# A change to a kernel

A Trainium2 kernel in raw Bass. Each change is traced through the code before it is run; then its result is given, and at the end why.

## The inputs

From the reference program:

~~~python
kernel_name = 'mk_gnn_preln_d1_gnn_r8_0f360e'
_drawn_inputs = setup_inputs
def setup_inputs(seed: int=0):
    np.random.seed(seed)
    _w = jnp.asarray
    def _rec_inputs():
        import jax
        import jax.numpy as jnp
        _gk = jax.random.key(seed)
        x = -0.0009044 + 1 * jax.random.normal(jax.random.fold_in(_gk, 1), (12500, 16), jnp.float32)
        src = jax.random.randint(jax.random.fold_in(_gk, 2), (400000,), 0, 12500, jnp.int32)
        dst = jnp.minimum((12500 * jax.random.uniform(jax.random.fold_in(_gk, 3), (400000,)) ** 2.0).astype(jnp.int32), 99999)
        _o = jnp.argsort(dst, stable=True)
        src = src[_o]
        dst = dst[_o]
        edge_attr_64 = -2.32664e-05 + 0.999985 * jax.random.normal(jax.random.fold_in(_gk, 12), (400000, 64), jnp.float32)
        edge_weight1 = jax.random.uniform(jax.random.fold_in(_gk, 13), (400000, 1), jnp.float32, 0.0, 1)
        return (x, src, dst, edge_attr_64, edge_weight1)
    x, src, dst, edge_attr_64, edge_weight1 = _rec_inputs()
    def _L0_gnn_setup():
        import jax, jax.numpy as jnp
        import numpy as np
        N_NODES = 12500
        N_EDGES = 800000
        H = 16
        RF_DIM = 64
        key = jax.random.key(seed)
        ks = jax.random.split(key, 7)
        feat = jax.random.normal(ks[0], (N_NODES, H), dtype=jnp.float32)
        review_feat = jax.random.normal(ks[1], (N_EDGES, RF_DIM), dtype=jnp.float32)
        edge_w = jax.random.uniform(ks[2], (N_EDGES, 1), dtype=jnp.float32)
        src_idx = jax.random.randint(ks[3], (N_EDGES,), 0, N_NODES, dtype=jnp.int32)
        dst_idx = jax.random.randint(ks[4], (N_EDGES,), 0, N_NODES, dtype=jnp.int32)
        b1 = float(np.sqrt(6.0 / (H + H)))
        W_node = jax.random.uniform(ks[5], (H, H), minval=-b1, maxval=b1, dtype=jnp.float32)
        b2 = float(np.sqrt(6.0 / (H + RF_DIM)))
        W_review = jax.random.uniform(ks[6], (H, RF_DIM), minval=-b2, maxval=b2, dtype=jnp.float32)
        return {'feat': feat, 'review_feat': review_feat, 'edge_w': edge_w, 'src_idx': src_idx, 'dst_idx': dst_idx, 'W_node': W_node, 'W_review': W_review}
    _L0_gnn_all = _L0_gnn_setup()
    _L0_gnn_in = {k: v for k, v in _L0_gnn_all.items() if k in ('W_node', 'W_review')}
    del _L0_gnn_all
    return {'x': x, 'src': src, 'dst': dst, 'edge_attr_64': edge_attr_64, 'edge_weight1': edge_weight1, 'L0_gnn_W_node': _L0_gnn_in['W_node'], 'L0_gnn_W_review': _L0_gnn_in['W_review']}
def setup_inputs(seed=0):
    import zlib
    import numpy as np
    out = dict(_drawn_inputs(seed))
    spreads = {}
    factors = {}
    for name, (base, spread) in spreads.items():
        noise = np.random.default_rng([zlib.crc32(name.encode()), seed]).standard_normal(out[name].shape)
        drawn = base * np.exp(spread * noise) if base else spread * noise
        out[name] = jnp.asarray(drawn.astype(out[name].dtype))
    for name, factor in factors.items():
        out[name] = (out[name] * factor).astype(out[name].dtype)
    return out
~~~

## The kernel

This version passes the check below. Parts that the changes do not touch are left out, as marked.

~~~python
from contextlib import ExitStack
import concourse.bass as bass
from concourse import mybir
ALU = mybir.AluOpType
ACT = mybir.ActivationFunctionType
AX = mybir.AxisListType
F32 = mybir.dt.float32
I32 = mybir.dt.int32
F16 = mybir.dt.float16
U8 = mybir.dt.uint8
P = 128
J = 5
GROUP = J * P
WINDOW = 64
EPS = 1e-5
# ... lines 16 to 23 stand in the diff
LOW = NA * P
STEPS = 16
RANKS = P // STEPS
WIDTH = (4, 6, 7, 7, 7, 8, 8, 8, 8, 8, 8, 8, 7, 7, 6, 5)
BACK = (12.0, 10.0, 12.0, 13.0, 12.0, 14.5, 15.0, 15.5, 16.25, 17.5, 17.0, 16.5, 15.0, 16.0, 14.0, 13.0)
WIDEST = 8
COPIES = [sum(w > WIDEST // 2 for w in WIDTH[:x]) for x in range(STEPS + 1)]
# ... lines 31 to 36 stand in the diff
START = [start_of(j) for j in range(P)]
BLOCKS = STEPS // 2
COLS = 2 * RANKS
HOT = COLS * LISTS + 4
# ... lines 41 to 58 stand in the diff
    src: bass.AP,
    dst: bass.AP,
    edge_attr: bass.AP,
# ... lines 62 to 65 left out
):
    N, H = x.shape
    E, R = edge_attr.shape
    F = R + H
    FS = R + 2 * H
    C = LISTS
    NP = N // C
    TILES = E // P
    NG = TILES // J
    NQ = GATHERED * GROUPS
    NSG = SORTED * GROUPS
# ... lines 77 to 83 stand in the diff
    BLOCK = 32
    QB = NPAD // (4 * BLOCK)
    ROUNDS = 7
    RB = QB // ROUNDS
    LAST = (N - 3 * QB * BLOCK) // BLOCK
    REST_ROWS = N - (3 * QB + LAST) * BLOCK
    assert QB == ROUNDS * RB and 0 < REST_ROWS and QB - RB < LAST < QB
    def by_blocks(dram, sbuf, low, high):
# ... lines 92 to 96 left out
        if high == QB:
            yield (dram[N - REST_ROWS:N, :], sbuf[3 * BLOCK:3 * BLOCK + REST_ROWS, LAST, :])
    with ExitStack() as ctx:
        def sb(name, shape, dt=F32):
            return ctx.enter_context(nc.sbuf_tensor(name, shape, dt))
        def sem(name):
            return ctx.enter_context(nc.semaphore(name))
        acc_raw = sb("acc", [P, N + WINDOW])
        acc = acc_raw[0:FS, :]
        base_row = acc_raw[FS:FS + 1, 0:NG].bitcast(I32)
        rel_t = sb("rel_t", [P, TILES])
# ... lines 108 to 115 stand in the diff
        low_all = sb("low_all", [P, 2, HOT], F16)
        big = sb("big", [P, 2 * NA * HOT // 2 + P * H])
        masked = sb("masked", [C, RANKS, FOLD, H])
        hot = big[:, 0:NA * HOT].bitcast(F16).rearrange("p (k a n) -> p k a n", k=2, a=NA)
        found_h = big[0:C, NA * HOT:NA * HOT + P * H].rearrange("p (j f) -> p j f", f=H)
# ... lines 121 to 126 left out
        beyond = big[0:C, NA * HOT:NA * HOT + SORTED * P].rearrange("p (u j) -> p u j", j=P)
        x_blocks = big[:, at:at + QB * H].rearrange("p (k f) -> p k f", f=H)
        out_sb = big[:, at + QB * H:at + 2 * QB * H].rearrange("p (k f) -> p k f", f=H)
# ... lines 130 to 137 stand in the diff
        mid = sb("mid", [P, RS * J * (FS + WINDOW + WINDOW // 2)])
        vals_s = mid[:, 0:RS * J * FS].rearrange("p (s j f) -> p s j f", s=RS, f=FS)
        sel_s = mid[:, RS * J * FS:RS * J * (FS + WINDOW)].rearrange("p (s j w) -> p s j w", s=RS, w=WINDOW)
        hit_s = mid[:, RS * J * (FS + WINDOW):].bitcast(F16).rearrange("p (s j w) -> p s j w", s=RS, w=WINDOW)
        x_sb = mid[0:C, 0:NP * H].rearrange("p (i f) -> p i f", f=H)
        xc = mid[0:C, NP * H:2 * NP * H].rearrange("p (i f) -> p i f", f=H)
        sq = mid[0:C, 2 * NP * H:3 * NP * H].rearrange("p (i f) -> p i f", f=H)
# ... lines 145 to 152 stand in the diff
        iota_i = sel_p[:, 0, 0:2, :].rearrange("p j w -> p (j w)").bitcast(I32)
        back_row = sel_p[:, 0, 2:4, :].rearrange("p j w -> p (j w)")
        start_row = sel_p[:, 3, 0:2, :].rearrange("p j w -> p (j w)")
        stat = sel_p[0:C, 1:3].rearrange("p s j w -> p (s j w)")[:, 0:4 * NP].rearrange("p (k i) -> p k i", k=4)
        iota = sb("iota", [P, P])
        edge_no = sb("edge_no", [P, P], F16)
        own_i = sb("own_i", [P, NA], I32)
        own = sb("own", [P, NA])
        digit = sb("digit", [P, WIDEST], F16)
        width_row = sb("width_row", [P, P])
        top_row = sb("top_row", [P, P])
        zeros = sb("zeros", [P, H])
        ones = sb("ones", [P, P])
        w_rows = sb("w_rows", [H, FS])
        w_cols = sb("w_cols", [FS, BLOCK])
        span = sb("span", [C, 3, J])
        reach = sb("reach", [1, 4])
        reach_i = sb("reach_i", [1, 1], I32)
        over = sb("over", [P, 2])
        turn = sb("turn", [P, 8])
# ... lines 173 to 176 left out
        found = [ctx.enter_context(nc.psum_tensor(f"found{i}", [P, 2 * BANK], F32)) for i in range(2)]
# ... lines 178 to 186 left out
        digits_made = sem("digits_made")
# ... lines 188 to 214 left out
        begun_sp, begun_pool, begun_act, begun_dve, begun_pe = [sem(f"begun_{e}") for e in ("sp", "pool", "act", "dve", "pe")]
# ... lines 216 to 230 left out
        perm_in = sem("perm_in")
        unsorted = sem("unsorted")
        h_placed = sem("h_placed")
        ea_s = [sem(f"ea_s{s}") for s in range(RS)]
        ea_p = [sem(f"ea_p{s}") for s in range(RP)]
        h_in = [sem(f"h_in{s}") for s in range(RP)]
        hit_s_in = sem("hit_s_in")
        hit_p_in = sem("hit_p_in")
        sel_s_in = sem("sel_s_in")
        sel_p_in = sem("sel_p_in")
        summed_s = sem("summed_s")
        summed_p = sem("summed_p")
        acc_step = sem("acc_step")
# ... lines 244 to 262 left out
        HALF_F = H // 2
        def groups_ahead(x):
            return SUMS[x + 2] if x + 2 < STEPS else SUMS[x + 2 - STEPS]
        def groups_unsorted(x):
            return SUMS[x + 1] if x + 1 < STEPS else []
        def seg_p(x):
            return seg[x % 2][0:F, 0:WINDOW]
        def seg_s(g):
            x = step_of(g)
            n = 1 + g - SUMS[x][0]
            return seg[x % 2][0:FS, n * WINDOW:(n + 1) * WINDOW]
        def edge_of(g):
# ... lines 275 to 280 stand in the diff
        @block.sync
        def _(sp):
# ... lines 283 to 285 left out
            sp.dma_start(src_place[:, GATHERED:, :], src_tiles[:, GATHERED:, :]).then_inc(src_in, 16)
            sp.dma_start(src_place[:, 0:GATHERED, :], src_tiles[:, 0:GATHERED, :]).then_inc(rest_in, 16)
# ... lines 288 to 293 left out
            for i in range(2):
                sp.dma_start(h_ext[i * NPAD + N:(i + 1) * NPAD, :], zeros[0:NPAD - N, :]).then_inc(h_second, 16)
            sp.dma_start(low_dram[:, SORTED * P * LISTS:], zeros[0:1, 0:2].bitcast(F16)).then_inc(low_stored, 16)
            sp.wait_ge(h_done, 1)
            sp.dma_start(h_ext[0:N, :].rearrange("(p i) f -> p i f", p=C), xc).then_inc(h_stored, 16)
            sp.dma_start(h_ext[NPAD:NPAD + N, :].rearrange("(p i) f -> p i f", p=C), xc).then_inc(h_second, 16)
# ... lines 300 to 302 left out
            def load_low(u, b, slot):
                nc.sync.dma_start(low_all[:, slot, :], low_dram[:, bass.ds(u * (P * LISTS) + b * (COLS * LISTS), HOT)].to_broadcast([P, HOT])
                             ).then_inc(low_in[slot], 16)
            def load_s(u, g):
                rows = edge_attr[bass.ds((u + GATHERED) * (LISTS * P) + g * GROUP, GROUP), :]
                sp.dma_start(vals_s[:, g % RS, :, 0:R], rows.rearrange("(j e) f -> e j f", j=J)).then_inc(ea_s[g % RS], 16)
            def load_p(q, slot):
                rows = edge_attr[bass.ds(q * GROUP, GROUP), :]
                sp.dma_start(vals_p[:, slot, :, 0:R], rows.rearrange("(j e) f -> e j f", j=J)).then_inc(ea_p[slot], 16)
            end = sp.alloc_register("end_sp")
            sp.reg_mov(end, 1 << 20)
            with sp.Fori(0, end) as ps:
                sp.wait_ge(pass_open, ps + 1)
                sp.sem_inc(begun_sp, 1)
                roll = sp.value_load(turn_i[0:1, 0:1], min_val=0, max_val=ROUNDS_SRC - 1)
                sp.dma_start(h_rows.rearrange("p (k f) -> p k f", f=H),
                             h_ext[bass.ds(roll * (SHIFT * P), NPAD), :].rearrange("(k p) f -> p k f", p=P)).then_inc(h_back, 16)
                for q in range(RP):
                    load_p(q, q)
                sp.wait_ge(digits_made, 2)
                for g in range(RS):
                    load_s(0, g)
                def low_ahead(u, x, next_u):
                    b = x // 2
                    sp.wait_ge(hot_in, ps * (SORTED * BLOCKS) + u * BLOCKS + b + 1)
                    sp.sem_inc(begun_sp, 1)
                    if b + 2 < BLOCKS:
                        load_low(u, b + 2, b % 2)
                    else:
                        load_low(next_u, b + 2 - BLOCKS, b % 2)
# ... lines 333 to 339 stand in the diff
                    if g + RS < GROUPS:
                        load_s(u, g + RS)
                    else:
                        load_s(u + 1, g + RS - GROUPS)
# ... lines 344 to 364 stand in the diff
                sp.wait_ge(reach_done, ps + 1)
                sp.sem_inc(begun_sp, 1)
                sp.reg_load(end, reach_i[0:1, 0:1])
            loops = passes_on(sp)
            ahead = sp.snap(loops * (SORTED * BLOCKS // 2 * 16) + 16)
            sp.wait_ge(low_in[0], ahead)
# ... lines 371 to 376 stand in the diff
                for dram, place in by_blocks(out, out_sb, low_round * RB, high_round * RB):
                    sp.dma_start(dram, place).then_inc(out_stored, 16)
# ... lines 379 to 381 left out
        def _(pool):
# ... lines 383 to 390 left out
            nc.gpsimd.iota(iota_i, pattern=[[1, P]], base=0, channel_multiplier=0).then_inc(rows_made, 1)
            nc.gpsimd.iota(own_i[:], pattern=[[P, NA]], base=0, channel_multiplier=1)
            for x in range(STEPS):
                nc.gpsimd.memset(width_row[:, x * RANKS:(x + 1) * RANKS], float(WIDTH[x]))
# ... lines 395 to 401 left out
            nc.gpsimd.memset(acc, 0.0).then_inc(acc_step, 1)
# ... lines 403 to 406 left out
            with pool.Fori(0, end) as ps:
                pool.wait_ge(pass_open, ps + 1)
                pool.wait_ge(h_back, ps * 16 + 16)
                pool.sem_inc(begun_pool, 1)
                nc.gpsimd.tensor_copy(table[:, 0].rearrange("p k f -> p (k f)"), h_rows).then_inc(top_done, 1)
                pool.wait_ge(top_done, ps + 1)
                pool.sem_inc(begun_pool, 1)
                nc.gpsimd.tensor_tensor(table[:, 1].rearrange("p k f -> p (k f)"), h_rows,
                                        table[:, 0].rearrange("p k f -> p (k f)"), ALU.subtract).then_inc(table_done, 1)
                for q in range(NQ):
                    if q >= RP:
                        pool.wait_ge(summed_p, ps * NQ + (q - RP + 1))
                        pool.sem_inc(begun_pool, 1)
                    for j in range(J):
# ... lines 421 to 423 left out
                        ).then_inc(h_in[q % RP], 16)
                pool.wait_ge(reach_done, ps + 1)
                pool.sem_inc(begun_pool, 1)
                pool.reg_load(end, reach_i[0:1, 0:1])
        @block.scalar
        def _(act):
            act.wait_ge(src_in, 16)
            nc.scalar.copy(src_f[:, GATHERED * P:], src_i[:, GATHERED * P:]).then_inc(src_float, 1)
# ... lines 432 to 434 left out
            nc.scalar.copy(src_f[:, 0:GATHERED * P], src_i[:, 0:GATHERED * P]).then_inc(src_float, 1)
# ... lines 436 to 446 left out
            nc.scalar.copy(w_cols[:, 0:H], turn_bank[FIRST_W % 4][0:FS, 0:H]).then_inc(placed, 1)
# ... lines 448 to 460 left out
            for b in range(2):
                nc.scalar.dma_start(low_all[:, b, :], low_dram[:, b * COLS * LISTS:b * COLS * LISTS + HOT].to_broadcast([P, HOT])
# ... lines 463 to 472 left out
            with act.Fori(0, end) as ps:
                def weigh(sel, hit, tile):
                    for j in range(J):
                        last = nc.scalar.activation(sel[:, j, :], hit[:, j, :], ACT.Copy, scale=wgt_t[:, bass.ds(tile + j, 1)])
# ... lines 477 to 483 stand in the diff
                def place_h(u, g):
                    act.wait_ge(unsorted, ps * NSG + u * GROUPS + SUMS[step_of(g)][-1] + 1)
                    nc.scalar.copy(vals_s[:, g % RS, :, R:FS],
                                   edge_of(g).rearrange("p (q f) -> p q f", f=2 * H)).then_inc(h_placed, 1)
                def round_ranks(u):
                    for i in range(2):
                        act.wait_ge(ranks_turned, ps * (2 * SORTED) + u * 2 + i + 1)
# ... lines 491 to 500 stand in the diff
                round_ranks(0)
                with act.Fori(0, SORTED - 1) as t:
# ... lines 503 to 517 stand in the diff
                act.wait_ge(reach_done, ps + 1)
                act.sem_inc(begun_act, 1)
                act.reg_load(end, reach_i[0:1, 0:1])
        @block.vector
        def _(dve):
# ... lines 523 to 527 left out
            dve.sem_inc(pass_open, 1)
            dve.wait_ge(x_in, 16)
            link(nc.vector.tensor_reduce(stat[:, 0, :], x_sb, AX.X, ALU.add))
            link(nc.vector.tensor_scalar(stat[:, 1, :], stat[:, 0, :], 1.0 / H, None, ALU.mult))
            link(nc.vector.tensor_tensor(xc, x_sb, stat[:, 1, :].unsqueeze(2).to_broadcast([C, NP, H]), ALU.subtract))
            link(nc.vector.tensor_tensor(sq, xc, xc, ALU.mult))
            link(nc.vector.tensor_reduce(stat[:, 0, :], sq, AX.X, ALU.add))
            nc.vector.tensor_scalar(stat[:, 1, :], stat[:, 0, :], 1.0 / H, EPS, ALU.mult, ALU.add).then_inc(var_done, 1)
# ... lines 536 to 543 left out
            nc.vector.scalar_tensor_tensor(out=xc, in0=xc, scalar=0.0,
                                           in1=stat[:, 3, :].unsqueeze(2).to_broadcast([C, NP, H]),
                                           op0=ALU.max, op1=ALU.mult).then_inc(h_done, 1)
# ... lines 547 to 564 left out
            nc.vector.tensor_scalar(w_rows[:, R:FS], w_rows[:, R:FS], 1.0 / SCALE, None, ALU.mult).then_inc(w_scaled, 1)
# ... lines 566 to 569 left out
            link(nc.vector.tensor_scalar(start_row, start_row, ROUNDER, None, ALU.add))
            link(nc.vector.tensor_scalar(start_row, start_row, ROUNDER, None, ALU.subtract))
            link(nc.vector.tensor_scalar(top_row[:], width_row[:], float(-NA), float(CHUNKS), ALU.mult, ALU.add))
            link(nc.vector.tensor_tensor(start_row, start_row, top_row[:], ALU.min))
            link(nc.vector.tensor_scalar(start_row, start_row, float(P), None, ALU.mult))
            dve.wait_ge(turned, FIRST_W)
            link(nc.vector.tensor_scalar(node, key_a, 1.0 / P, 0.5 / P - 0.5, ALU.mult, ALU.add))
            link(nc.vector.tensor_scalar(node, node, ROUNDER, None, ALU.add))
            link(nc.vector.tensor_scalar(node, node, ROUNDER, None, ALU.subtract))
            nc.vector.scalar_tensor_tensor(out=key_b, in0=node, scalar=float(-P), in1=key_a, op0=ALU.mult, op1=ALU.add).then_inc(pos_done, 1)
# ... lines 580 to 583 left out
            link(nc.vector.tensor_scalar(temp, node, 0.0, float(NPAD), ALU.is_lt, ALU.mult))
            link(nc.vector.tensor_tensor(node, node, temp, ALU.add))
            link(nc.vector.tensor_scalar(temp, node, 1.0 / LOW, 0.5 / LOW - 0.5, ALU.mult, ALU.add))
            link(nc.vector.tensor_scalar(temp, temp, ROUNDER, None, ALU.add))
# ... lines 588 to 596 stand in the diff
            by_group = dst_f.rearrange("c (s e) -> c s e", s=J)
            link(nc.vector.tensor_reduce(span[:, 0, :], by_group, AX.X, ALU.min))
            link(nc.vector.tensor_reduce(span[:, 2, :], by_group, AX.X, ALU.max))
            nc.vector.tensor_tensor(span[:, 1, :], span[:, 2, :], span[:, 0, :], ALU.subtract).then_inc(span_done, 1)
            nc.vector.tensor_tensor(by_group, by_group, span[:, 0, :].unsqueeze(2).to_broadcast([C, J, GROUP]),
# ... lines 602 to 604 left out
            dve.wait_ge(digits_made, 2)
            dve.wait_ge(placed, FIRST_REL)
            dve.wait_ge(low_in[0], 16)
            for a in range(NA):
                last = hot_column(0, a)
            last.then_inc(hot_in, 1)
# ... lines 611 to 613 left out
            link(nc.vector.tensor_scalar(reach[:, 1:2], reach[:, 0:1], 1.0 / WINDOW, 0.5 / WINDOW - 0.5, ALU.mult, ALU.add))
# ... lines 615 to 620 left out
            with dve.Fori(0, end) as ps:
# ... lines 622 to 631 left out
                def mark(u):
                    nc.vector.tensor_tensor(mask[:], digit_now[:, bass.ds(u, 1), :].rearrange("p o j -> p (o j)").unsqueeze(1).to_broadcast([C, WIDEST, P]),
                                            digit[0:C, :].unsqueeze(2).to_broadcast([C, WIDEST, P]), ALU.is_equal).then_inc(mask_in, 1)
# ... lines 635 to 638 left out
                def mask_low(u, x):
                    before = ps * (SORTED * STEPS) + u * STEPS + x
                    dve.wait_ge(found_in, before + 1)
                    if x == 0:
                        dve.wait_ge(mask_in, ps * SORTED + u + 1)
                    dve.wait_ge(chosen, before)
                    nc.vector.tensor_tensor(masked[:], rows_of(x, 0, FOLD), masks_of(x, 0, FOLD), ALU.mult).then_inc(masked_low, 1)
                def copy_high(u, x):
# ... lines 647 to 649 left out
                    dve.sem_inc(begun_dve, 1)
                    nc.vector.copy_predicated(masked[:, :, 0:WIDTH[x] - FOLD, :], masks_of(x, FOLD, WIDTH[x]), rows_of(x, FOLD, WIDTH[x])).then_inc(masked_in, 1)
                def fold_four(u, x):
# ... lines 653 to 656 left out
                    nc.vector.tensor_tensor(masked[:, :, 0:2, :], masked[:, :, 0:2, :], masked[:, :, 2:4, :], ALU.add).then_inc(folded, 1)
                def fold_two(u, x):
                    dve.wait_ge(folded, ps * (SORTED * STEPS) + u * STEPS + (x + 1))
                    nc.vector.tensor_tensor(found_h[:, x * RANKS:(x + 1) * RANKS, :], masked[:, :, 0, :], masked[:, :, 1, :], ALU.add).then_inc(chosen, 1)
                def find_hits(hit, tile):
# ... lines 662 to 668 stand in the diff
                    pairs = pos_t[:, bass.ds(u, 1), g * J:(g + 1) * J, :].rearrange("p o q i -> p (o q) i")
                    nc.vector.tensor_tensor(perm[:, g % RS].rearrange("p q (e i) -> p q e i", i=2),
                                            edge_no[:].rearrange("p (e i) -> p e i", i=2).unsqueeze(1).to_broadcast([P, J, P // 2, 2]),
                                            pairs.unsqueeze(2).to_broadcast([P, J, P // 2, 2]),
                                            ALU.is_equal).then_inc(perm_in, 1)
                def add_p(q, x, before):
                    base = dve.value_load(base_row[0:1, bass.ds(q, 1)], min_val=0, max_val=N)
                    dve.wait_ge(summed_p, ps * NQ + q + 1)
                    dve.wait_ge(acc_step, before)
                    window = acc[0:F, bass.ds(base, WINDOW)]
                    nc.vector.scalar_tensor_tensor(out=window, in0=seg_p(x),
                                                   scalar=count_p[0:F, 0:1], in1=window, op0=ALU.mult, op1=ALU.add).then_inc(acc_step, 1)
                def add_s(u, g, before):
                    base = dve.value_load(base_row[0:1, bass.ds(u * GROUPS + (NQ + g), 1)], min_val=0, max_val=N)
                    dve.wait_ge(summed_s, ps * NSG + u * GROUPS + SUMS[step_of(g)][-1] + 1)
                    dve.wait_ge(acc_step, before)
                    window = acc[:, bass.ds(base, WINDOW)]
                    nc.vector.scalar_tensor_tensor(out=window, in0=seg_s(g),
                                                   scalar=count_s[0:FS, 0:1], in1=window, op0=ALU.mult, op1=ALU.add).then_inc(acc_step, 1)
                def split_ranks(u):
                    for i in range(2):
                        dve.wait_ge(ranks_turned, ps * (2 * SORTED) + u * 2 + i + 1)
                        dve.wait_ge(rank_top, ps * (2 * SORTED) + u * 2 + i + 1)
                        fs = slice(i * HALF_F, (i + 1) * HALF_F)
                        nc.vector.tensor_tensor(by_rank[:, 1, fs, :],
# ... lines 694 to 701 stand in the diff
                        mask_low(0, step - 1)
                        copy_high(0, step - 1)
# ... lines 704 to 732 stand in the diff
                    mark(u)
                    for step in range(STEPS):
# ... lines 735 to 742 left out
                            fold_two(u, step - 1)
                        for g in groups_unsorted((step + 1) % STEPS):
# ... lines 745 to 751 stand in the diff
                            hits_s(t if step + 2 < STEPS else t + 1, g)
                    mask_low(u, STEPS - 1)
                    copy_high(u, STEPS - 1)
                    fold_four(u, STEPS - 1)
                    fold_two(u, STEPS - 1)
                    add_of_p(STEPS - 1)
# ... lines 758 to 764 stand in the diff
                    nxt[0] += 1
                    ins.then_inc(next_step, 1)
                    dve.wait_ge(next_step, ps * NEXT + nxt[0])
                    dve.sem_inc(begun_dve, 1)
                for step in range(STEPS + 1):
                    if step + 1 < STEPS:
                        for g in groups_unsorted(step + 1):
                            make_perm(u, g)
                    if step == 0:
                        nc.vector.tensor_tensor(beyond, digit0[:], width_row[0:C, :].unsqueeze(1).to_broadcast([C, SORTED, P]), ALU.is_ge
                                                ).then_inc(next_step, 1)
                    if step == 1:
                        dve.wait_ge(next_step, ps * NEXT + 1)
                        nc.vector.tensor_reduce(over[0:C, 0:1], beyond.rearrange("p u j -> p (u j)"), AX.X, ALU.max).then_inc(over_found, 1)
                    if step == 4:
                        dve.wait_ge(over_all, ps + 1)
                        after(nc.vector.tensor_scalar(turn[:, 1:2], found[0][:, 0:1], 1.0, float(ROUNDS_SRC - 1), ALU.min, ALU.mult))
                        after(nc.vector.tensor_scalar(turn[:, 1:2], turn[:, 1:2], 1.0, None, ALU.add))
                        after(nc.vector.tensor_tensor(reach[:, 2:3], reach[:, 1:2], turn[0:1, 1:2], ALU.mult))
                        nc.vector.tensor_copy(reach_i[:], reach[:, 2:3]).then_inc(reach_done, 1)
                    if step == 5:
                        after(nc.vector.tensor_scalar(turn[:, 0:1], turn[:, 0:1], 1.0, None, ALU.add))
                        after(nc.vector.tensor_tensor(turn[:, 2:3], turn[:, 0:1], turn[:, 1:2], ALU.is_lt))
                        after(nc.vector.tensor_tensor(turn[:, 0:1], turn[:, 0:1], turn[:, 2:3], ALU.mult))
                        after(nc.vector.tensor_scalar(turn[:, 3:4], turn[:, 2:3], float(-WINDOW), float(WINDOW), ALU.mult, ALU.add))
# ... lines 790 to 797 stand in the diff
                    if step == 8:
                        after(nc.vector.tensor_tensor(beyond, digit_now[:], top_row[0:C, :].unsqueeze(1).to_broadcast([C, SORTED, P]), ALU.is_lt))
                    if step == 9:
                        after(nc.vector.scalar_tensor_tensor(out=digit_now[:], in0=beyond, scalar=100.0, in1=digit_now[:], op0=ALU.mult, op1=ALU.add))
                    if step:
# ... lines 803 to 814 stand in the diff
                    if step == STEPS - 2:
                        dve.wait_ge(hit_s_in, ps * NSG + NSG)
                        dve.wait_ge(hit_p_in, ps * NQ + NQ)
                        after(nc.vector.tensor_scalar(rel_t[:], rel_t[:], turn[:, 3:4], None, ALU.subtract))
                dve.wait_ge(acc_step, ps * NG + NG + 1)
                after(nc.vector.tensor_copy(count_p[:], turn[:, 6:7]))
                after(nc.vector.tensor_tensor(count_s[:], turn[:, 6:7], h_only[:], ALU.max))
                after(nc.vector.tensor_scalar(base_row, base_row, turn[FS:FS + 1, 3:4], float(N), ALU.add, ALU.min))
                assert nxt[0] == NEXT, nxt
                dve.wait_ge(x_again, ps * (16 * 5) + 16 * 5)
                dve.sem_inc(pass_open, 1)
                dve.wait_ge(reach_done, ps + 1)
                dve.sem_inc(begun_dve, 1)
                dve.reg_load(end, reach_i[0:1, 0:1])
            for r in range(ROUNDS):
# ... lines 830 to 836 left out
                nc.vector.tensor_tensor(out_sb[:, blocks, :], back[:, :, 0:H], x_blocks[:, blocks, :],
                                        ALU.add).then_inc(out_done, 1)
        @block.tensor
        def _(pe):
            pe.wait_ge(ident_done, 1)
            turns = [0]
            def turn_blocks(tiles):
# ... lines 844 to 847 left out
                for q, tile in enumerate(tiles):
                    last = nc.tensor.transpose(turn_bank[n % 4][:, q * C:(q + 1) * C], tile, ident[0:C, 0:C])
                last.then_inc(turned, 1)
# ... lines 851 to 858 left out
            nc.tensor.transpose(turn_bank[FIRST_W % 4][0:FS, 0:H], w_rows[:], ident[0:H, 0:H]).then_inc(turned, 1)
# ... lines 860 to 872 left out
            with pe.Fori(0, end) as ps:
                def look_up(u, x):
# ... lines 875 to 881 left out
                    for r in range(RANKS):
# ... lines 883 to 885 left out
                        for a in range(NA):
                            for part in range(2):
                                rows = table[:, part, first + a:first + a + NA * (WIDTH[x] - 1) + 1:NA, :]
                                last = nc.tensor.matmul(found[x % 2][:, r * P:r * P + n], hot[:, x // 2 % 2, a, col:col + P], rows,
                                                        start=(a == 0 and part == 0), stop=(a == NA - 1 and part == 1), skip_group_check=True)
                    last.then_inc(found_in, 1)
                def turn_ranks(u):
                    for i in range(2):
                        pe.wait_ge(chosen, ps * (SORTED * STEPS) + u * STEPS + STEPS)
                        for f in range(HALF_F):
                            last = nc.tensor.transpose(found[i][:, f * P:f * P + C], found_h[:, :, i * HALF_F + f], ident[0:C, 0:C])
                        last.then_inc(ranks_turned, 1)
                def unsort(u, g):
                    pe.wait_ge(perm_in, ps * NSG + u * GROUPS + g + 1)
                    for q in range(J):
                        last = nc.tensor.matmul(edge_of(g)[:, q * 2 * H:(q + 1) * 2 * H], perm[:, g % RS, q, :],
                                                by_rank[:, :, :, g * J + q].rearrange("p i f -> p (i f)"), start=True, stop=True)
# ... lines 903 to 914 stand in the diff
                    pe.wait_ge(sel_s_in, ps * NSG + u * GROUPS + g + 1)
                    pe.wait_ge(ea_s[g % RS], ps * (NSG // RS * 16) + u * (GROUPS // RS * 16) + (g // RS * 16 + 16))
                    pe.wait_ge(h_placed, ps * NSG + u * GROUPS + g + 1)
                    for j in range(J):
                        last = nc.tensor.matmul(seg_s(g), vals_s[:, g % RS, j, :], sel_s[:, g % RS, j, :],
# ... lines 920 to 938 stand in the diff
                        look_up(t + 1, step)
                        if step == 0:
                            pe.wait_ge(rank_in, ps * (2 * SORTED) + t * 2 + 2)
# ... lines 942 to 948 stand in the diff
                pe.wait_ge(rank_in, ps * (2 * SORTED) + 2 * SORTED)
# ... lines 950 to 958 stand in the diff
                        pe.wait_ge(over_found, ps + 1)
                        nc.tensor.matmul(found[0][:, 0:1], ones[0:C, :], over[0:C, 0:1], start=True, stop=True).then_inc(over_all, 1)
                pe.wait_ge(reach_done, ps + 1)
                pe.sem_inc(begun_pe, 1)
                pe.reg_load(end, reach_i[0:1, 0:1])
            loops = passes_on(pe)
            pe.wait_ge(acc_step, loops * NG + 1)
            for r in range(ROUNDS):
                for q in range(4):
                    first = (q * QB + r * RB) * BLOCK
                    last = nc.tensor.matmul(result[r][q * BLOCK:(q + 1) * BLOCK, 0:RB * BLOCK], w_cols[:],
                                            acc[:, first:first + RB * BLOCK], start=True, stop=True,
                                            tile_position=(0, q * BLOCK))
                last.then_inc(product, 1)
# ... lines 973 to 992 left out
~~~

## The check

Each version is built for the chip and then run in the instruction-level simulator with its race detector on. The run must end, and the outputs must be finite and agree with the reference within bounds. A version can fail by a data race, a semaphore race, a deadlock, NaN or inf, wrong values, a read of memory that it has not written, or a refusal by the build. The simulator fills memory that was never written with NaN and refuses most reads of bytes that still belong to an earlier tile.

## Change 1, to the kernel above

~~~diff
--- before.py
+++ after.py
@@ -16,8 +16,8 @@
 BANK = 512
 LISTS = 125
 CHUNK = 25 * P
-GATHERED = 10
-SORTED = 15
+GATHERED = 9
+SORTED = 16
 GROUPS = LISTS // J
 CHUNKS = 98
 NA = 4
@@ -31,6 +31,7 @@
 FOLD = WIDEST // 2
 SHIFT = 2 * NA
 ROUNDS_SRC = 12
+ZERO = 64
 def start_of(j):
     x = j // RANKS
     return int(min(max((49 * (2 * j + 1)) / 128 - BACK[x], 0) // 1, CHUNKS - NA * WIDTH[x]))
@@ -41,18 +42,20 @@
 SCALE = 8192.0
 ROUNDER = float(3 << 22)
 RS = 5
-RP = 8
-RH = 4
+RP = 7
+FIRST = 2
+PER_STEPS = STEPS - FIRST
 SUMS = [[]] + [list(range(25 * (x - 1) // 15, 25 * x // 15)) for x in range(1, STEPS)]
-REST = GATHERED * GROUPS - SORTED * STEPS
-PER_PHASE = STEPS + GROUPS
+PER_PHASE = PER_STEPS + GROUPS
+assert PER_STEPS % RP == 0
+def slot_of(x):
+    return (x - FIRST + 1) % RP
 def step_of(g):
     return [y for y in range(STEPS) if g in SUMS[y]][0]
-def place_p(x, last):
-    return min(x, REST if last else x) + sum(len(SUMS[y]) for y in range(x))
+def place_p(x):
+    return x - FIRST + sum(len(SUMS[y]) for y in range(x))
 def place_s(g, last):
-    x = step_of(g)
-    return min(x + 1, REST if last else x + 1) + g
+    return (0 if last else max(0, step_of(g) - FIRST + 1)) + g
 def bass_gnn_preln(
     nc: bass.Bass,
     x: bass.AP,
@@ -77,7 +80,7 @@
     QT = GATHERED * LISTS
     NPAD = CHUNKS * P
     assert E == C * CHUNK and TILES == (GATHERED + SORTED) * LISTS and N == C * NP
-    assert N <= NPAD <= N + WINDOW and REST > 0
+    assert N <= NPAD <= N + WINDOW and NQ == SORTED * PER_STEPS + 1
     h_ext = nc.dram_tensor("h_ext", (2 * NPAD, H), F32, kind="Internal").ap()
     low_dram = nc.dram_tensor("low_dram", (1, SORTED * P * LISTS + 4), F16, kind="Internal").ap()
     base_dram = nc.dram_tensor("base_dram", (2, NG), F32, kind="Internal").ap()
@@ -108,8 +111,8 @@
         wgt_t = sb("wgt_t", [P, TILES])
         idx_t = sb("idx_t", [P, QT], I32)
         pos_t = sb("pos_t", [P, SORTED, LISTS, 2], F16)
-        digit0 = sb("digit0", [C, SORTED, P], F16)
-        digit_now = sb("digit_now", [C, SORTED, P], F16)
+        digit0 = sb("digit0", [C, SORTED, P], U8)
+        digit_now = sb("digit_now", [C, SORTED, P], U8)
         table = sb("table", [P, 2, CHUNKS, H], F16)
         ident = sb("ident", [P, P])
         mask = sb("mask", [C, WIDEST, P], U8)
@@ -130,8 +133,8 @@
         turned_back = big[:, NA * HOT:NA * HOT + 2 * RB * BLOCK].rearrange("p (i k f) -> p i k f", i=2, f=BLOCK)
         assert at + 2 * QB * H <= NA * HOT
         key_a = src_f[:, GATHERED * P:].rearrange("p (u j) -> p u j", j=P)
-        by_rank_raw = sb("by_rank", [P, LISTS * H])
-        by_rank = by_rank_raw[:].bitcast(F16).rearrange("p (i f l) -> p i f l", i=2, f=H)
+        by_rank_raw = sb("by_rank", [P, max(LISTS * H, SORTED * P)])
+        by_rank = by_rank_raw[:, 0:LISTS * H].bitcast(F16).rearrange("p (i f l) -> p i f l", i=2, f=H)
         key_b = by_rank_raw[0:C, 0:SORTED * P].rearrange("p (u j) -> p u j", j=P)
         node = wgt_f[:, 0:SORTED * P].rearrange("p (u j) -> p u j", j=P)
         low_sb = by_rank_raw[:, 0:SORTED * LISTS // 2 + 1].bitcast(F16)[:, 0:SORTED * LISTS].rearrange("p (u l) -> p u l", l=LISTS)
@@ -145,8 +148,8 @@
         temp = mid[0:C, 0:SORTED * P].rearrange("p (u j) -> p u j", j=P)
         span_row = mid[0:1, RS * J * FS:RS * J * FS + 2 * NG].rearrange("p (k g) -> p k g", k=2)
         vals_p = sb("vals_p", [P, RP, J, F])
-        sel_p = sb("sel_p", [P, RH, J, WINDOW])
-        hit_p = sb("hit_p", [P, RH, J, WINDOW], F16)
+        sel_p = sb("sel_p", [P, RP, J, WINDOW])
+        hit_p = sb("hit_p", [P, RP, J, WINDOW], F16)
         perm_raw = sb("perm", [P, RS * P * J // 2])
         perm = perm_raw[:].bitcast(F16).rearrange("p (s q e) -> p s q e", s=RS, q=J)
         h_rows = perm_raw[:, 0:CHUNKS * H]
@@ -275,6 +278,10 @@
             x = step_of(g)
             n = g - SUMS[x][0]
             return edge_h[(x + 1) % 2][:, n * HP:(n + 1) * HP]
+        def groups_of(slot):
+            return -(-(NQ - slot) // RP)
+        def loads_of(slot):
+            return groups_of(slot) + 1
         def passes_on(eng):
             eng.wait_ge(reach_done, 1)
             return eng.value_load(reach_i[0:1, 0:1], min_val=1, max_val=ROUNDS_SRC * (N // WINDOW + 1))
@@ -333,7 +340,7 @@
                 def sums_p(q, x):
                     sp.wait_ge(summed_p, ps * NQ + q + 1)
                     sp.sem_inc(begun_sp, 1)
-                    load_p(q + RP, x % RP)
+                    load_p(q + RP, slot_of(x))
                 def sums_s(u, g):
                     sp.wait_ge(summed_s, ps * NSG + u * GROUPS + g + 1)
                     sp.sem_inc(begun_sp, 1)
@@ -344,21 +351,21 @@
                 for step in range(STEPS):
                     if step % 2 == 0:
                         low_ahead(0, step, 1)
-                    sums_p(step, step)
+                    if step >= FIRST - 1:
+                        sums_p(step - 1, step)
                 with sp.Fori(0, SORTED - 1) as t:
                     u_next = sp.snap((t + 2) % SORTED)
                     for step in range(STEPS):
                         if step % 2 == 0:
                             low_ahead(t + 1, step, u_next)
-                        sums_p((t + 1) * STEPS + step, step)
+                        if step >= FIRST:
+                            sums_p(t * PER_STEPS + (STEPS - FIRST + 1 + step - FIRST), step)
                         for g in SUMS[step]:
                             sums_s(t, g)
                 sp.wait_ge(ranks_turned, ps * (2 * SORTED) + 2 * SORTED)
                 for dram, place in by_blocks(x, x_blocks, 0, QB):
                     sp.dma_start(place, dram).then_inc(x_again, 16)
                 for step in range(STEPS):
-                    if SORTED * STEPS + step + RP < NQ:
-                        sums_p(SORTED * STEPS + step, step)
                     for g in SUMS[step]:
                         if g + RS < GROUPS:
                             sums_s(SORTED - 1, g)
@@ -371,6 +378,10 @@
             sp.sem_inc(begun_sp, 1)
             sp.wait_ge(low_in[1], ahead)
             sp.sem_inc(begun_sp, 1)
+            for slot in range(RP):
+                loads = sp.snap(loops * (loads_of(slot) * 16))
+                sp.wait_ge(ea_p[slot], loads)
+                sp.sem_inc(begun_sp, 1)
             stored = 0
             for low_round, high_round in ((0, 3), (3, 6), (6, ROUNDS)):
                 sp.wait_ge(out_done, high_round)
@@ -477,7 +488,7 @@
                     return last
                 def sel_of_p(q, x):
                     act.wait_ge(hit_p_in, ps * NQ + q + 1)
-                    weigh(sel_p[:, x % RH], hit_p[:, x % RH], q * J).then_inc(sel_p_in, 1)
+                    weigh(sel_p[:, slot_of(x)], hit_p[:, slot_of(x)], q * J).then_inc(sel_p_in, 1)
                 def sel_of_s(u, g):
                     act.wait_ge(hit_s_in, ps * NSG + u * GROUPS + g + 1)
                     weigh(sel_s[:, g % RS], hit_s[:, g % RS], u * LISTS + (QT + g * J)).then_inc(sel_s_in, 1)
@@ -491,10 +502,10 @@
                         nc.scalar.copy(by_rank[:, 0, i * HALF_F:(i + 1) * HALF_F, :],
                                        found[i][:].rearrange("p (f l) -> p f l", l=P)[:, :, 0:C]).then_inc(rank_top, 1)
                 act.wait_ge(pass_open, ps + 1)
-                sel_of_p(0, 0)
-                sel_of_p(1, 1)
+                sel_of_p(0, FIRST - 1)
                 for step in range(STEPS):
-                    sel_of_p(step + 2, step + 2)
+                    if step + 2 < STEPS:
+                        sel_of_p(step + 1, step + 2)
                     if step + 2 >= STEPS:
                         for g in groups_ahead(step):
                             sel_of_s(0, g)
@@ -503,15 +514,14 @@
                     for step in range(STEPS):
                         for g in SUMS[step]:
                             place_h(t, g)
-                        sel_of_p((t + 1) * STEPS + (step + 2), step + 2)
+                        if step + 2 < STEPS:
+                            sel_of_p(t * PER_STEPS + (STEPS - FIRST + 1 + step), step + 2)
                         for g in groups_ahead(step):
                             sel_of_s(t if step + 2 < STEPS else t + 1, g)
                     round_ranks(t + 1)
                 for step in range(STEPS):
                     for g in groups_unsorted(step):
                         place_h(SORTED - 1, g)
-                    if SORTED * STEPS + step + 2 < NQ:
-                        sel_of_p(SORTED * STEPS + step + 2, step + 2)
                     if step + 2 < STEPS:
                         for g in groups_ahead(step):
                             sel_of_s(SORTED - 1, g)
@@ -588,9 +598,9 @@
             link(nc.vector.tensor_scalar(temp, temp, ROUNDER, None, ALU.subtract))
             nc.vector.scalar_tensor_tensor(out=key_a, in0=temp, scalar=float(-LOW), in1=node, op0=ALU.mult, op1=ALU.add).then_inc(low_done, 1)
             nc.vector.tensor_copy(digit0[:], temp).then_inc(digits_made, 1)
-            nc.vector.tensor_copy(digit_now[:], temp).then_inc(digits_made, 1)
+            nc.vector.tensor_scalar(digit_now[:], temp, float(ZERO), None, ALU.add).then_inc(digits_made, 1)
             nc.vector.tensor_copy(own[:], own_i[:])
-            nc.vector.tensor_copy(digit[:], iota[:, 0:WIDEST])
+            nc.vector.tensor_scalar(digit[:], iota[:, 0:WIDEST], float(ZERO), None, ALU.add)
             link(nc.vector.tensor_copy(edge_no[:], iota[:]))
             dve.wait_ge(dst_in, 16)
             link(nc.vector.tensor_scalar(dst_f, dst_i, float(N), None, ALU.min))
@@ -662,7 +672,7 @@
                     return nc.vector.tensor_tensor(hit, iota[:, 0:WINDOW].unsqueeze(1).to_broadcast([P, J, WINDOW]),
                                                    rel_t[:, bass.ds(tile, J)].unsqueeze(2).to_broadcast([P, J, WINDOW]), ALU.is_equal)
                 def hits_p(q, x):
-                    find_hits(hit_p[:, x % RH], q * J).then_inc(hit_p_in, 1)
+                    find_hits(hit_p[:, slot_of(x)], q * J).then_inc(hit_p_in, 1)
                 def hits_s(u, g):
                     find_hits(hit_s[:, g % RS], u * LISTS + (QT + g * J)).then_inc(hit_s_in, 1)
                 def make_perm(u, g):
@@ -694,8 +704,7 @@
                                                 found[i][:].rearrange("p (f l) -> p f l", l=P)[:, :, 0:C],
                                                 by_rank[:, 0, fs, :], ALU.subtract).then_inc(rank_in, 1)
                 added = ps * NG + 1
-                hits_p(0, 0)
-                hits_p(1, 1)
+                hits_p(0, FIRST - 1)
                 mark(0)
                 for step in range(STEPS):
                     if step:
@@ -704,29 +713,33 @@
                     make_hot(0, step)
                     if step:
                         fold_four(0, step - 1)
-                        add_p(step - 1, step - 1, added + (step - 1))
+                        if step >= FIRST:
+                            add_p(step - 2, step - 1, added + (step - 2))
                         fold_two(0, step - 1)
                     if step == STEPS - 1:
                         for g in SUMS[1]:
                             make_perm(0, g)
-                    hits_p(step + 2, step + 2)
-                    if step + 2 >= STEPS:
+                    if step + 2 < STEPS:
+                        hits_p(step + 1, step + 2)
+                    else:
                         for g in groups_ahead(step):
                             hits_s(0, g)
                 mask_low(0, STEPS - 1)
                 copy_high(0, STEPS - 1)
                 fold_four(0, STEPS - 1)
                 fold_two(0, STEPS - 1)
-                add_p(STEPS - 1, STEPS - 1, added + (STEPS - 1))
+                add_p(STEPS - 2, STEPS - 1, added + (STEPS - 2))
                 split_ranks(0)
                 with dve.Fori(0, SORTED - 1) as t:
-                    added_t = dve.snap(ps * NG + t * PER_PHASE + (STEPS + 1))
+                    added_t = dve.snap(ps * NG + t * PER_PHASE + (PER_STEPS + 2))
                     u = t + 1
                     def add_of_p(x):
+                        if x < FIRST:
+                            return
                         if SUMS[x]:
                             dve.wait_ge(summed_s, ps * NSG + t * GROUPS + SUMS[x][-1] + 1)
                             dve.sem_inc(begun_dve, 1)
-                        add_p((t + 1) * STEPS + x, x, added_t + place_p(x, False))
+                        add_p(t * PER_STEPS + (STEPS - FIRST + 1 + x - FIRST), x, added_t + place_p(x))
                     def add_of_s(x, n):
                         if n < len(SUMS[x]):
                             add_s(t, SUMS[x][n], added_t + place_s(SUMS[x][n], False))
@@ -745,7 +758,8 @@
                             make_perm(t if step + 1 < STEPS else t + 1, g)
                         if step:
                             add_of_s(step - 1, 0)
-                        hits_p((t + 1) * STEPS + (step + 2), step + 2)
+                        if step + 2 < STEPS:
+                            hits_p(t * PER_STEPS + (STEPS - FIRST + 1 + step), step + 2)
                         if step:
                             add_of_s(step - 1, 1)
                         for g in groups_ahead(step):
@@ -758,7 +772,7 @@
                     add_of_s(STEPS - 1, 0)
                     add_of_s(STEPS - 1, 1)
                     split_ranks(u)
-                added = ps * NG + (STEPS + 1 + (SORTED - 1) * PER_PHASE)
+                added = ps * NG + (PER_STEPS + 2 + (SORTED - 1) * PER_PHASE)
                 u = SORTED - 1
                 nxt = [1]
                 def after(ins):
@@ -790,8 +804,8 @@
                     if step == 6:
                         after(nc.vector.tensor_copy(turn_i[:], turn[0:1, 0:1]))
                         after(nc.vector.tensor_scalar(turn[:, 6:7], turn[:, 0:1], 0.0, None, ALU.is_equal))
-                        after(nc.vector.tensor_scalar(turn[:, 4:5], turn[:, 0:1], -2.0, None, ALU.mult))
-                        after(nc.vector.tensor_scalar(turn[:, 5:6], turn[:, 6:7], -2000.0, -2.0, ALU.mult, ALU.add))
+                        after(nc.vector.tensor_scalar(turn[:, 4:5], turn[:, 0:1], -2.0, float(ZERO), ALU.mult, ALU.add))
+                        after(nc.vector.tensor_scalar(turn[:, 5:6], turn[:, 6:7], -2000.0, float(ZERO - 2), ALU.mult, ALU.add))
                     if step == 7:
                         after(nc.vector.tensor_scalar(top_row[:], width_row[:], turn[:, 5:6], None, ALU.add))
                         after(nc.vector.tensor_scalar(digit_now[:], digit0[:], turn[0:C, 4:5], None, ALU.add))
@@ -803,12 +817,8 @@
                         if SUMS[step - 1]:
                             dve.wait_ge(summed_s, ps * NSG + u * GROUPS + SUMS[step - 1][-1] + 1)
                             dve.sem_inc(begun_dve, 1)
-                        if step - 1 < REST:
-                            add_p(SORTED * STEPS + step - 1, step - 1, added + place_p(step - 1, True))
                         for g in SUMS[step - 1]:
                             add_s(u, g, added + place_s(g, True))
-                    if step + 2 < REST:
-                        hits_p(SORTED * STEPS + step + 2, step + 2)
                     if step + 2 < STEPS:
                         for g in groups_ahead(step):
                             hits_s(u, g)
@@ -903,12 +913,11 @@
                     last.then_inc(unsorted, 1)
                 def sum_p(q, turn_of_slot, x):
                     pe.wait_ge(sel_p_in, ps * NQ + q + 1)
-                    slot = x % RP
-                    in_pass = -(-(NQ - slot) // RP)
-                    pe.wait_ge(ea_p[slot], ps * (in_pass * 16) + turn_of_slot * 16 + 16)
-                    pe.wait_ge(h_in[slot], ps * (in_pass * J * 16) + turn_of_slot * (J * 16) + J * 16)
+                    slot = slot_of(x)
+                    pe.wait_ge(ea_p[slot], ps * (loads_of(slot) * 16) + turn_of_slot * 16 + 16)
+                    pe.wait_ge(h_in[slot], ps * (groups_of(slot) * J * 16) + turn_of_slot * (J * 16) + J * 16)
                     for j in range(J):
-                        last = nc.tensor.matmul(seg_p(x), vals_p[:, slot, j, :], sel_p[:, x % RH, j, :],
+                        last = nc.tensor.matmul(seg_p(x), vals_p[:, slot, j, :], sel_p[:, slot_of(x), j, :],
                                                 start=(j == 0), stop=(j == J - 1))
                     last.then_inc(summed_p, 1)
                 def sum_s(u, g):
@@ -920,19 +929,19 @@
                                                 start=(j == 0), stop=(j == J - 1))
                     last.then_inc(summed_s, 1)
                 def bank_free(before, x, last):
-                    if x >= 2:
-                        added = (place_s(SUMS[x - 2][-1], last) if SUMS[x - 2] else place_p(x - 2, last)) + 1
-                        pe.wait_ge(acc_step, before + added)
+                    if x >= 2 and SUMS[x - 2]:
+                        pe.wait_ge(acc_step, before + place_s(SUMS[x - 2][-1], last) + 1)
                 pe.wait_ge(pass_open, ps + 1)
                 pe.wait_ge(table_done, ps + 1)
                 for step in range(STEPS):
                     look_up(0, step)
-                    if step >= 2:
-                        pe.wait_ge(acc_step, ps * NG + (1 + step - 1))
-                    sum_p(step, step // RP, step)
+                    if step - 2 >= FIRST - 1:
+                        pe.wait_ge(acc_step, ps * NG + (1 + step - 2))
+                    if step >= FIRST - 1:
+                        sum_p(step - 1, (step - 1) // RP, step)
                 turn_ranks(0)
                 with pe.Fori(0, SORTED - 1) as t:
-                    added_t = pe.snap(ps * NG + t * PER_PHASE + (STEPS + 1))
+                    added_t = pe.snap(ps * NG + t * PER_PHASE + (PER_STEPS + 2))
                     for step in range(STEPS):
                         if step < 2:
                             pe.wait_ge(rank_in, ps * (2 * SORTED) + t * 2 + step + 1)
@@ -942,7 +951,9 @@
                         for g in groups_unsorted(step):
                             unsort(t, g)
                         bank_free(added_t, step, False)
-                        sum_p((t + 1) * STEPS + step, t * 2 + 2 + step // RP, step)
+                        if step >= FIRST:
+                            q = STEPS - FIRST + 1 + step - FIRST
+                            sum_p(t * PER_STEPS + q, t * (PER_STEPS // RP) + q // RP, step)
                         for g in SUMS[step]:
                             sum_s(t, g)
                     turn_ranks(t + 1)
@@ -950,9 +961,7 @@
                 for step in range(STEPS):
                     for g in groups_unsorted(step):
                         unsort(SORTED - 1, g)
-                    bank_free(ps * NG + (STEPS + 1 + (SORTED - 1) * PER_PHASE), step, True)
-                    if step < REST:
-                        sum_p(SORTED * STEPS + step, SORTED * 2 + step // RP, step)
+                    bank_free(ps * NG + (PER_STEPS + 2 + (SORTED - 1) * PER_PHASE), step, True)
                     for g in SUMS[step]:
                         sum_s(SORTED - 1, g)
                     if step == 2:
~~~

### Trace

1. The diff, in order.
- GATHERED 10 to 9, SORTED 15 to 16. ZERO = 64 is new.
- RP 8 to 7, RH is removed, and FIRST, PER_STEPS, slot_of, place_p and place_s set a new order.
- The assert on REST gives way to `NQ == SORTED * PER_STEPS + 1`.
- digit0 and digit_now become U8. by_rank_raw widens. sel_p and hit_p take RP slots.
- groups_of and loads_of are new.
- SP: sums_p runs on fewer steps, loads always run ahead, and final waits on ea_p are added.
- ACT, DVE and PE: no edge group of the gathered kind at steps 0 and 1, nor in the last phase. DVE digits are offset by ZERO. bank_free is narrower.

2. Totals. NQ = 9*25 = 225 and 16*14+1 = 225, so the assert holds. NSG = 400 and NG = 625. The first phase sums q = 0..14 at x = 1..15. Each of 15 trips sums 14 more, 210, giving 225. Adds number 15 + 15*39 + 25 = 625, matching the wait `ps * NG + NG + 1`. hits_p and sel_of_p each run 1 + 14 + 210 = 225 times.

3. Do slots agree between pool (`h_in[q % RP]`) and slot_of(x)? In the first phase q = x-1, and slot_of is (x-1)%7. In trip t, q = 14t+15+x-2, and mod 7 this is (x+13)%7 = (x-1)%7. The turn is q//7. Trip 0, x=2 gives 15//7 = 2, slot 1. At t=14, x=15, q = 196+28 = 224 has turn 28+4 = 32 and slot 0. groups_of(0) = 33, so turn 32 is the last.

4. Add order. added_t = 39t+16; acc_step after the memset and 15 adds is 16. In a trip, SUMS[1] = {0}: place_s(0) = 0. x=2: place_p = 0+1 = 1, then s 1 and 2 at 2 and 3. x=15: place_p = 13+23 = 36, s 23 and 24 at 37 and 38. The next trip starts at 39. The last phase places s at g, 0..24. The counts are dense, so no add starves.

5. PSUM seg banks. First phase, step 3 writes bank 1, last read by add q=0. PE waits for 1+3-2 = 2, the memset plus q=0. Step 4 waits for 3, covering q=1. Trip step 2 no longer waits in bank_free, since SUMS[0] is empty. Can it overwrite bank 0 while x=14 of the previous phase is being read? `pe.wait_ge(rank_in, ...)` at steps 0 and 1 is met by split_ranks, which DVE issues after every add of the previous phase; VectorE is strict FIFO. The last phase has the same guard at `ps * (2 * SORTED) + 2 * SORTED`. Step 3 waits for added_t+1, the add of s 0; step 4 waits for added_t+4, covering s 0, p, s 1, s 2.

6. add_of_p now returns before its summed_s wait when x = 1. No gathered sum is read there. add_s for g=0 has its own wait on summed_s up to SUMS[1][-1]+1, and that comes at step 2, before hits_s(5) reuses slot 0 at that step and before make_perm(5) at step 3. Nothing loses its guard.

7. hit_p and sel_p reuse. In the first phase DVE writes hit q = step+1 after waiting in add_p for summed_p of q = step-2. The earlier holder is q-7 = step-6, already summed. ACT writes sel only after hit_p_in for q, which follows that wait. In a trip, step 13 writes q = 14t+28 with q = 14t+25 already added. Setup views of sel_p use slots 0, 1, 2, 3; seven slots contain them, and stat needs 400 of 640 words.

8. U8 digits. Node lies in 0..12543 and LOW = 512, so temp is 0..24; digit_now is 64..88, and digit is 64..71, exact in F16. Could a later round go below 0? `-2*turn + 64` with turn up to 11 gives at least 42. The threshold is width+62, so below it adding 100 gives at most 169, under 255. In round 0 the threshold is about -1930, and nothing is added. All values are whole and nonnegative. `beyond` stays float, and VectorE computes in fp32.

9. Setup views. key_b needs 2048 words, and by_rank_raw is max(2000, 2048). beyond takes 2048 words, the same as P*H. temp takes 2048 words of mid, below span_row at 2400, but now reaches vals_s slot 4. load_s waits for digits_made 2, the last reader of temp. key_a is src_f from 9*128, 16*128 long, if src_f is 25*128. Its declaration and the turn_blocks calls are left out.

10. Space per partition. The changes are: idx_t -500, pos_t +500, digits -3584, by_rank +192, vals_p -1600, sel_p +3840, hit_p +1920; total +768 bytes. Printed tensors: acc 50256, rel_t and wgt_t 25000, idx_t 4500, pos_t 8000, digits 4096, table 6272, ident and mask 1536, low_all 8016, big 40256, masked 2048, by_rank 8192, mid 19200, vals_p 11200, sel_p 8960, hit_p 4480, perm 6400, smaller ones about 3050. That is about 211460 of about 212,800, with a few small left-out tensors (count_p, count_s, turn_i, h_only). About 1,300 bytes remain for these and padding. It probably fits.

11. DMA run-ahead. load_p(q+7) now always runs, up to q = 231; rows end at 232*640 = 148480, inside 400000. Slot 0 gets 34 loads, matching loads_of. Each is issued after summed_p for its slot's former group. With one pass, the new `sp.wait_ge(ea_p[slot], loads)` meets exactly the total. With a second pass, is the unused load q = 225..231 ordered before `load_p(q, q)` at the pass head? SP waits only for pass_open there. The Trainium skill's DMA page states that same-queue DMAs are not ordered, so the order of the two DMA writes to one slot rests on what that wait proves. This needs more than one pass.

12. How many passes? Sorted dst has its steepest spread at the end, about 2*12500/400000*640 = 40 nodes per group, inside WINDOW 64, so reach gives one. The other factor is whether any source digit reaches width_row; that data preparation is left out. The widths and BACK values look fitted to avoid it, and no printed line shows an overflow.

13. SP order against deadlock: sums_p(q) waits for PE's sum at the same step; PE needs ea_p, h_in and sel for q, all prefetched 7 or 2 ahead. Pool waits for summed_p q-6. No cycle appears.

14. Weighing. Indices, banks and counts agree. The riskiest new access is the unconsumed load at the end of a pass; on one pass the final ea_p waits close it. The space margin is second. The forecast is a pass.

Verdict before the run: it passes the check (chance of passing: 73 in 100).

### Result

The version failed with a data race.

~~~text
RaceCondition: Single-core race (core 0)
WRITE(perm) without proper synchronization with prior op READ(perm) which is PE instruction #21608, but this WRITE is only synchronized with PE instructions through #21607.
Prior Instruction I-14145 :  PE Matmult wait:S[perm_in]>=R[PE_tmp_14142] out=[dt.float32@edge_h0_set:[[512, 128], [1, 32]]] in=[dt.float16@by_rank_set:[[4096, 128], [125, 32]], dt.float16@perm_set:[[3200, 128], [1, 128]]] start_tensor_calc=True stop_tensor_calc=True tile_size=(128, 128) tile_position=(0, 0) 
Current Instruction I-10105 : DVE TensorTensor out=[dt.float16@perm_set:[[3200, 128], [1, 640]]] in=[dt.float16@edge_no_set:[[128, 128], [0, 5], [1, 128]], dt.float16@pos_t_set+3800:[[4000, 128], [2, 5], [0, 64], [1, 2]]] op=AluOpType.is_equal  update:S[perm_in]++1
~~~

## Trying a fix

The write is DVE's make_perm. Its pos_t offset 3800 is 15*250 + 50, so u = 15, g = 5, slot 0. The PE read is the q = 0 matmul of unsort(15, 0); DVE is ordered only through #21607. In the last phase DVE makes g = 5 at the top of step 2, before add_s for g = 0 at that step. At step 1, SUMS[0] is empty, so the deleted `add_p(SORTED * STEPS + step - 1, ...)` supplied the only wait behind PE's step 0. Trace step 6 placed this write at step 3. From step 3 on, summed_s closes each reuse; in the trips mask_low's found_in does, its call likely standing in left-out lines. The repair waits for `unsorted` of g - RS directly, without restoring a gathered group.

~~~diff
--- before.py
+++ after.py
@@ -784,4 +784,6 @@
                     if step + 1 < STEPS:
                         for g in groups_unsorted(step + 1):
+                            if g >= RS:
+                                dve.wait_ge(unsorted, ps * NSG + u * GROUPS + (g - RS + 1))
                             make_perm(u, g)
                     if step == 0:
~~~

For g = 5 the wait is ps*400 + 376, reached by the last matmul of unsort(15, 0), so all five reads of slot 0 precede the write. PE makes that increment without needing perm for g = 5, so no cycle arises, and later groups wait for sums already required. Further increments follow in PE order, as for ACT's waits. The space evidently fits. What remains is a second guard lost in the last phase, or wrong values. Chance of passing: 85 in 100.

The patched version passed the check.

The run confirms that this race is gone and that the version fits and ends; on a chip the patched version was not run. The wait for group 5 cures the fault and keeps the whole change. "later groups wait for sums already required" is loose to the point of being false: groups 6 to 24 wait for `unsorted`, which the `summed_s` waits already imply, so those 19 waits add nothing. That `found_in` guards the trips rests partly on left-out lines.

## Why change 1 failed

The deciding rule, from the message and the Trainium skill's overview page: engines run independently, and only semaphores order them. Before the change, the `summed_p` wait of the last phase's first `add_p` was met by a sum that PE issues after `unsort(SORTED - 1, 0)`, so it protected perm slot 0 indirectly. On a chip the overwrite is possible, if PE is late enough; not run.

The trace in hindsight. Step 6 went wrong: "before make_perm(5) at step 3. Nothing loses its guard." It looked only at the trips and misplaced the call: `groups_unsorted(step + 1)` is SUMS[step + 2], which puts group 5 at step 2. In the trips `found_in` of look_up x = 1, issued after unsort(t, 0), appears to cover it; the last phase has no look_up. No step asked who orders perm slot 0 there once `add_p` and its wait are gone.

Step 1 is also too broad where it says that no gathered group stands at steps 0 and 1: in the first phase q = 0 is summed at step 1, as step 2 counts.

Step 14 named the unconsumed loads as the riskiest access. The patched version keeps them unchanged and passes, and the several-pass case in step 11 is not shown by any run. Step 10's guess that the space suffices is borne out by the runs.

To carry over. When a block of work is removed from a loop phase, list the waits inside it and, for each ring slot rewritten afterwards in that same phase, find the remaining wait that covers the slot's last reader, starting at the first reuse, where guards on empty lists skip.
